# A change to a kernel

A Trainium2 kernel in raw Bass. Each change is traced through the code before it is run; then its result is given, and at the end why.

## The inputs

The reference program's inputs, by name, type and shape:

~~~text
x: float32 [64, 128, 256]
ctx_1024: float32 [64, 128, 256]
mask_BxS2_ik0: int32 [64, 128]
g_xattn: float32 [1]
g_ffn: float32 [1]
L0_xattn_Wq: float32 [256, 256]
L0_xattn_bq: float32 [256]
L0_xattn_Wk: float32 [256, 256]
L0_xattn_bk: float32 [256]
L0_xattn_Wv: float32 [256, 256]
L0_xattn_bv: float32 [256]
L0_ffn_Wg: float32 [8, 256]
L0_ffn_W1: float32 [8, 512, 256]
L0_ffn_W2: float32 [8, 256, 512]
L0_ffn_W3: float32 [8, 512, 256]
~~~

## The kernel

This version passes the check below. Parts that the changes do not touch are left out, as marked.

~~~python
from contextlib import ExitStack
import numpy as np
import concourse.bass as bass
from concourse import mybir
F32 = mybir.dt.float32
BF16 = mybir.dt.bfloat16
FP16 = mybir.dt.float16
F32R = mybir.dt.float32r
I32 = mybir.dt.int32
U32 = mybir.dt.uint32
ALU = mybir.AluOpType
ACT = mybir.ActivationFunctionType
AX_X = mybir.AxisListType.X
P = 128
D = 256
HEADS = 16
DH = 16
GB = 4
GT = GB * P
KD = D // P
VW = 32
# ... lines 22 to 24 left out
E = 8
F = 512
ROW = D + E
# ... lines 28 to 31 left out
MASK_ROW, MAX_ROW = SPLIT, SPLIT + 1
A_K, B_K = SPLIT + 1, SPLIT + 3
MAGIC = 1597463007.0
# ... lines 35 to 40 stand in the diff
    def back(self, n):
        return Batch(self.k, self.s - n, self.total)
    @property
    def ok(self):
        return not isinstance(self.k, int) or 0 <= 8 * self.k + self.s < self.total
    def times(self, n, more=0):
        return self.k * (8 * n) + (self.s * n + more)
    def turn(self, ring, n, more=0):
        return self.k * (8 // ring * n) + (self.s // ring * n + more)
    @property
    def tok(self):
        return self.k * (8 * P) + self.s * P
    @property
    def j(self):
        return self.s % GB
    @property
    def group(self):
        return Group(self.k, self.s // GB, self.total // GB)
class Group:
    def __init__(self, k, p, total):
        self.k, self.p, self.total = k + p // 2, p % 2, total
    def on(self, n):
        return Group(self.k, self.p + n, self.total)
    @property
    def ok(self):
        return not isinstance(self.k, int) or 0 <= 2 * self.k + self.p < self.total
    def times(self, n, more=0):
        return self.k * (2 * n) + (self.p * n + more)
    def turn(self, n, more=0):
        return self.k * n + more
# ... lines 71 to 76 stand in the diff
class Chain:
    def __init__(self, eng, sem, base=0, passed=None):
        self.eng, self.sem, self.base, self.n, self.passed = eng, sem, base, 0, passed
    def link(self, ins):
        ins.then_inc(self.sem, 1)
        self.n += 1
        self.eng.wait_ge(self.sem, self.base + self.n)
        if self.passed is not None and not isinstance(self.base, int):
            self.eng.sem_inc(self.passed, 1)
def attention(nc, ctx, w, x, ctx_t, mask, g_x, wq, bq, wk, bk, wv, bv, wg_t, out, rows, scores_t,
              mask_bias):
    n_tok = x.shape[0]
    NB = n_tok // P
    NG = NB // GB
    def sb(name, shape, dt=F32):
        return ctx.enter_context(nc.sbuf_tensor(name, shape, dt))
    def sem(name):
        return ctx.enter_context(nc.semaphore(name))
    def bank(name, dt=F32):
# ... lines 96 to 102 stand in the diff
    gx_raw, gx = sb("gx_raw", [P, 1]), sb("gx", [P, 1])
    mask_nat = sb("mask_nat", [NB, P], I32)
    bias_nat = sb("bias_nat", [NB, P], BF16)
    x_in = [sb(f"x_in{p}", [P, GB, D]) for p in range(2)]
    c_t = [sb(f"c_t{p}", [P, KD, GT]) for p in range(2)]
    mask_b = [sb(f"mask_b{p}", [P, GT], I32) for p in range(2)]
# ... lines 109 to 120 left out
    rden, o_n = sb("rden", [P, HEADS]), sb("o_n", [P, D])
    x_res = [sb(f"x_res{p}", [P, GB, D]) for p in range(2)]
    x2 = [sb(f"x2_{p}", [P, GB, D]) for p in range(2)]
    stats2 = sb("stats2", [P, 6])
    mv2 = [sb(f"mv2_{p}", [P, GB, 2]) for p in range(2)]
    v2, y2, t2 = sb("v2", [P, GB]), sb("y2", [P, GB]), sb("t2", [P, GB])
# ... lines 127 to 133 stand in the diff
    f_ps = bank("f_ps")
    m_ps = bank("m_ps")
    o_ps = bank("o_ps")
    s_wq, s_wk, s_wv, s_misc = sem("s_wq"), sem("s_wk"), sem("s_wv"), sem("s_misc")
    s_ones, s_zero, s_rows1 = sem("s_ones"), sem("s_zero"), sem("s_rows1")
# ... lines 139 to 150 left out
    mt_done, nhi_done, nmid_done = sem("mt_done"), sem("nhi_done"), sem("nmid_done")
# ... lines 152 to 155 left out
    xn2_done, xt2_done, xt2_out = sem("xn2_done"), sem("xt2_done"), sem("xt2_out")
    r_done, r_out, st_done, st_out = sem("r_done"), sem("r_out"), sem("st_done"), sem("st_out")
# ... lines 158 to 160 left out
    s_sc = sem("s_sc")
    def steps(eng, step):
# ... lines 163 to 165 left out
        with eng.Fori(2, NG // 2 - 1, 1) as k:
            for s in range(2 * GB):
                step(eng, Batch(k, s, NB))
        for g in range(NG - 2, NG + 4):
            for j in range(GB):
                step(eng, Batch(g // 2, 4 * (g % 2) + j, NB))
# ... lines 172 to 179 stand in the diff
            i, turn = (at - back) % len(O_USES), (at - back) // len(O_USES)
            (_, what, n) = O_USES[i]
            if what == "ot":
                use = Batch(g.k, 4 * g.p + n + 4 * turn, NB).back(4)
                if use.ok:
                    return wait(eng, ot_out, use.times(1, 1))
# ... lines 186 to 194 stand in the diff
            def load_const(dst, src, ready):
                sp.dma_start(dst, src).then_inc(ready, 16)
            def square(m):
                return m.rearrange("(k p) n -> p k n", p=P)
            def over_rows(v):
                return v.rearrange("(a n) -> a n", a=1).to_broadcast([P, v.shape[0]])
            def load_x(g):
                if g.ok:
                    wait(sp, s_xn, g.times(4, -4))
                    sp.sem_inc(passed, 1)
                    sp.dma_start(x_in[g.p][:], x[bass.ds(g.tok, GT), :].rearrange("(t p) d -> p t d", p=P)).then_inc(s_x[g.p], 16)
            def load_c(g):
                if g.ok:
                    wait(sp, f_done, g.times(8, -8))
                    sp.sem_inc(passed, 1)
                    wait(sp, f_free[1], g.times(4, -5))
                    sp.sem_inc(passed, 1)
                    sp.dma_start(c_t[g.p][:], ctx_t[:, bass.ds(g.tok, GT)].rearrange("(k p) t -> p k t", p=P)).then_inc(s_c[g.p], 16)
                    sp.dma_start(mask_b[g.p][:], mask.rearrange("b (a s) -> a (b s)", a=1)[:, bass.ds(g.tok, GT)].to_broadcast([P, GT])).then_inc(s_c[g.p], 16)
# ... lines 214 to 226 left out
            def stack_k(g):
# ... lines 228 to 230 left out
                sp.sem_inc(passed, 1)
                sp.dma_start(k_st[g.p][MASK_ROW:MASK_ROW + 1, :, :],
                             mask_bias[0:1, bass.ds(g.tok, GT)].unsqueeze(1).to_broadcast([1, HEADS, GT])).then_inc(s_k[g.p], 16)
# ... lines 234 to 238 left out
            def residual(g):
                if g.ok:
                    wait(sp, x2_done, g.times(4, -4))
                    sp.sem_inc(passed, 1)
                    sp.dma_start(x_res[g.p][:], x[bass.ds(g.tok, GT), :].rearrange("(t p) d -> p t d", p=P)).then_inc(s_res[g.p], 16)
            def max_rows(b):
                if b.ok:
                    sp.wait_ge(nmid_done, b.times(1, 1))
                    for i in range(2):
                        r = MAX_ROW + i
                        sp.dma_start(q_st[b.group.p][r:r + 1, :, b.j * P:(b.j + 1) * P], neg_m[b.s % 2][:, i, :]).then_inc(s_m[b.s % 2], 16)
            def store_x2(g):
                if g.ok:
                    sp.wait_ge(x2_done, g.times(4, 4))
                    sp.sem_inc(passed, 1)
                    sp.dma_start(out[bass.ds(g.tok, GT), :].rearrange("(t p) d -> p t d", p=P), x2[g.p][:]).then_inc(s_out[g.p], 16)
            def store_scores(g):
# ... lines 256 to 262 stand in the diff
                    sp.sem_inc(passed, 1)
                    sp.dma_start(rows[bass.ds(g.tok, GT), :].rearrange("(t p) d -> p t d", p=P), row[g.p][:]).then_inc(s_row[g.p], 16)
            load_x(Group(0, 0, NG))
            load_const(wq_sb[:], square(wq), s_wq)
            load_const(bq_sb[:], bq, s_wq)
# ... lines 268 to 275 left out
            for p in range(2):
                load_const(q_st[p][MASK_ROW:MASK_ROW + 1, :, :], ones_bf[:], s_rows1)
                for i in range(2):
                    load_const(k_st[p][MAX_ROW + i:MAX_ROW + i + 1, :, :], ones_bf[:], s_rows1)
            sp.wait_ge(s_bias, 1)
# ... lines 281 to 287 stand in the diff
            def step(sp, b):
                g = b.group
# ... lines 290 to 306 left out
            sp.wait_ge(s_sc, 16 * NG)
            sp.wait_ge(s_rows1, 16 * 6)
        @block.gpsimd
# ... lines 310 to 315 stand in the diff
                               pattern=[[-1, P]], channel_multiplier=1).then_inc(w["s_id"], 1)
            def rsqrt(c, var, v, y, t):
# ... lines 318 to 329 left out
            def ln1(g):
                if g.ok:
                    pool.wait_ge(s_mv1, g.times(4, 4))
                    wait(pool, s_xn, g.times(4))
                    pool.sem_inc(passed, 1)
                    scales(Chain(pool, s_ln1, g.times(LN_OPS), passed), mv1, v1, y1, t1, nm1)
            def ln2_scales(g):
                if g.ok:
                    pool.wait_ge(mv2_done, g.times(4, 4))
                    wait(pool, xn2_done, g.times(4))
                    pool.sem_inc(passed, 1)
                    scales(Chain(pool, ln2, g.times(LN_OPS), passed), mv2[g.p], v2, y2, t2, nm2)
            def split_q(g, m):
                if g.ok:
                    pool.wait_ge(q_mid, g.times(2, m + 1))
                    pool.tensor_tensor(q_part[:, LO, m, :], q_rest[:, m, :], q_part[:, MID, m, :], ALU.subtract).then_inc(q_lo, 1)
            def rest_k(g, m):
                if g.ok:
                    pool.wait_ge(k_hi, g.times(2, m + 1))
                    pool.tensor_tensor(k_rest[:, m, :], k_val[:, m, :], k_part[:, HI, m, :], ALU.subtract).then_inc(k_r, 1)
            def split_k(g, m):
                if g.ok:
                    pool.wait_ge(k_mid, g.times(2, m + 1))
                    pool.tensor_tensor(k_part[:, LO, m, :], k_rest[:, m, :], k_part[:, MID, m, :], ALU.subtract).then_inc(k_lo, 1)
# ... lines 354 to 375 left out
        def _(act):
# ... lines 377 to 389 left out
            def mid_q(g, m):
                if g.ok:
                    act.wait_ge(f_free[m], g.times(4, 2))
                    act.activation(q_part[:, MID, m, :], q_rest[:, m, :], ACT.Copy).then_inc(q_mid, 1)
            def hi_k(g, m):
                if g.ok:
# ... lines 396 to 399 left out
                    act.activation(k_part[:, HI, m, :], k_val[:, m, :], ACT.Copy).then_inc(k_hi, 1)
            def mid_k(g, m):
                if g.ok:
                    act.wait_ge(k_r, g.times(2, m + 1))
                    act.activation(k_part[:, MID, m, :], k_rest[:, m, :], ACT.Copy).then_inc(k_mid, 1)
# ... lines 405 to 419 left out
            def neg_hi(b):
                if b.ok:
                    act.wait_ge(mt_done, b.times(1, 1))
                    wait(act, s_m[b.s % 2], b.turn(2, 32))
                    act.activation(neg_m[b.s % 2][:, 0, :], m_ps[0:HEADS, 0:P], ACT.Copy, scale=-1.0).then_inc(nhi_done, 1)
            def pv_copy(b):
                if b.ok:
                    act.wait_ge(pv_done, b.times(1, 1))
                    wait(act, ot_done, b.times(1, -1))
                    act.activation(o_t[b.s % 2][:], pv_ps[:].rearrange("p (a s) -> p a s", s=P), ACT.Copy).then_inc(pv_out, 1)
# ... lines 430 to 436 left out
            def xt2_copy(g, k):
                if g.ok:
                    act.wait_ge(xt2_done, g.times(2, k + 1))
                    wait(act, r_done, g.times(1))
                    act.activation(xn2_t[:, k, :], o_ps[:], ACT.Copy).then_inc(xt2_out, 1)
            def router_out(g):
                if g.ok:
# ... lines 444 to 450 stand in the diff
            for k in range(KD):
                xn_t_out(g, k)
            for m in range(KD):
# ... lines 454 to 459 left out
            act.wait_ge(s_misc, 16 * 3)
            act.activation(gx[:], gx_raw[:], ACT.Tanh).then_inc(s_gx, 1)
            def step(act, b):
# ... lines 463 to 468 left out
                if b.j == 2:
                    hi_k(f, 0)
# ... lines 471 to 478 stand in the diff
                    normalise2(g.on(-2), (0, 1))
                if b.j == 3:
                    normalise(g.on(2), (0, 1))
                exp(b.back(2), 0)
                exp(b.back(2), 1)
# ... lines 484 to 494 left out
                    normalise2(g.on(-2), (2, 3))
                if b.j == 3:
# ... lines 497 to 502 stand in the diff
                    mid_k(f, 1)
            steps(act, step)
        @block.vector
        def _(dve):
            dve.memset(ones_bf[:], 1.0).then_inc(s_ones, 1)
            def stats(g, ts):
# ... lines 509 to 514 left out
                dve.wait_ge(s_st1, g.times(4, ts[-1] + 1))
                dve.sem_inc(passed, 1)
                for t in ts:
                    dve.bn_aggr(mv1[:, t, :], stats1[:, t, :]).then_inc(s_mv1, 1)
            def rest_q(g, m):
                if g.ok:
                    dve.wait_ge(q_hi, g.times(2, m + 1))
                    wait(dve, q_lo, g.times(2, m - 1))
                    dve.scalar_tensor_tensor(out=q_rest[:, m, :], in0=f_bank(g, m)[:], scalar=bq_sb[:, m:m + 1],
                                             in1=q_part[:, HI, m, :], op0=ALU.add, op1=ALU.subtract).then_inc(f_free[m], 1)
# ... lines 525 to 545 left out
                        wait(dve, mt_done, b.times(1, -1))
                    dve.tensor_reduce(m_sb[b.s % 2][:, 4 * q:4 * q + 4], a_ps[q % 2][:].rearrange("p (h s) -> p h s", s=P),
                                      AX_X, ALU.max).then_inc(max_done, 1)
# ... lines 549 to 555 stand in the diff
                    dve.scalar_tensor_tensor(out=neg_m[b.s % 2][:, 1, :], in0=m_ps[0:HEADS, 0:P], scalar=-1.0,
                                             in1=neg_m[b.s % 2][:, 0, :], op0=ALU.mult, op1=ALU.subtract).then_inc(nmid_done, 1)
            def finish(b):
# ... lines 559 to 579 left out
                dve.wait_ge(st2_done, b.times(1, 1))
                wait(dve, ln2, g.times(LN_OPS, -LN_OPS))
                dve.sem_inc(passed, 1)
# ... lines 583 to 589 stand in the diff
            dve.tensor_scalar(bias_nat[:], mask_nat[:], -1.0, MASKED, ALU.add, ALU.mult).then_inc(s_bias, 1)
            dve.wait_ge(s_wq, 32)
            for m in range(KD):
# ... lines 593 to 601 left out
            def step(dve, b):
                f = b.group.on(1)
                maximum(b, 0)
                if b.j == 1:
                    stats(b.group.on(2), range(GB))
                if b.j == 1:
                    rest_q(f, 0)
                if b.j == 2:
                    make_k(f, 0)
# ... lines 611 to 618 stand in the diff
                if b.j == 1:
                    rest_q(f, 1)
                if b.j == 2:
                    make_k(f, 1)
# ... lines 623 to 628 stand in the diff
            pe.wait_ge(w["s_id"], 2)
            def front(g, u):
# ... lines 631 to 641 left out
                if u < 2:
                    pe.wait_ge(s_xn, g.times(4, 4))
                    for t in range(GB):
                        mm = pe.transpose(ps[:, t * P:(t + 1) * P], xn[:, t, u * P:(u + 1) * P], ident[:])
                elif u < 6:
# ... lines 647 to 654 left out
                    for k in range(KD):
                        mm = pe.matmul(ps[:], wt[:, k, i * P:(i + 1) * P], src[:, k, :], start=(k == 0), stop=(k == KD - 1))
                else:
                    if isinstance(g.k, int):
                        pe.wait_ge(s_wv, 32)
                    for t in range(2):
                        tok = (2 * (u - 6) + t) * P
                        for k in range(KD):
                            mm = pe.matmul(ps[:, t * D:(t + 1) * D], c_t[g.p][:, k, tok:tok + P], wv_sb[:, k, :],
                                           start=(k == 0), stop=(k == KD - 1))
                mm.then_inc(f_done, 1)
            def scores(b, q):
# ... lines 667 to 673 left out
                for i in range(4):
                    h, tok = 4 * q + i, slice(b.j * P, (b.j + 1) * P)
                    mm = pe.matmul(a_ps[q % 2][:, i * P:(i + 1) * P], q_st[g.p][0:A_K, h, tok], k_st[g.p][0:A_K, h, tok],
                                   start=True, stop=True)
                mm.then_inc(a_done, 1)
            def scores_t_(b, q):
# ... lines 680 to 685 left out
                for i in range(4):
                    h, tok = 4 * q + i, slice(b.j * P, (b.j + 1) * P)
                    mm = pe.matmul(b_ps[q % 2][:, i * P:(i + 1) * P], k_st[g.p][0:B_K, h, tok], q_st[g.p][0:B_K, h, tok],
                                   start=True, stop=True)
                mm.then_inc(b_done, 1)
            def values(b, q):
                if not b.ok:
                    return
                if q == 0:
                    pe.wait_ge(f_free[1], b.group.times(4, 4))
                    pe.wait_ge(f_free[0], b.group.times(4, 4))
                    wait(pe, pv_out, b.times(1))
                pe.wait_ge(exp_done, b.times(4, q + 1))
                for i in range(4):
                    h = 4 * q + i
                    mm = pe.matmul(pv_ps[VW * i:VW * (i + 1), q * P:(q + 1) * P], v_aug[b.group.p][:, b.j, h, :],
# ... lines 702 to 727 stand in the diff
            def out_back(b):
                use = b.back(4)
                if use.ok:
                    o_free(pe, b.group, OT_AT, b.j)
                    pe.wait_ge(pv_out, use.times(1, 1))
                    for a in range(4):
                        mm = pe.transpose(o_ps[:, a * P:(a + 1) * P], o_t[use.s % 2][:, a, :], ident[:])
                    mm.then_inc(ot_done, 1)
            def xn2_back(g, k, at):
                if g.ok:
                    o_free(pe, *at)
                    pe.wait_ge(xn2_done, g.times(4, 4))
                    for t in range(GB):
                        mm = pe.transpose(o_ps[:, t * P:(t + 1) * P], row[g.p][:, t, k * P:(k + 1) * P], ident[:])
                    mm.then_inc(xt2_done, 1)
# ... lines 743 to 749 stand in the diff
                for q in range(4):
                    scores(b, q)
# ... lines 752 to 761 stand in the diff
                        max_t(b)
                    if (b.j, q) == (3, 0):
# ... lines 764 to 773 stand in the diff
CUTS = 3
BIG = 1e30
# ... lines 776 to 782 stand in the diff
    TP = 2 * T
    EP = E // 2
    def sb(name, shape, dt=F32):
        return ctx.enter_context(nc.sbuf_tensor(name, shape, dt))
    def sem(name):
        return ctx.enter_context(nc.semaphore(name))
    sc = sb("sc", [P, n_tok // CHUNKS])
    ts = sb("ts", [TP, EP, P])
    same, before, group = sb("same", [P, P]), sb("before", [TP, TP]), sb("group", [TP, TP])
# ... lines 792 to 817 left out
    s_sc, s_ts, s_e = sem("s_sc2"), sem("s_ts"), sem("s_e2")
# ... lines 819 to 821 left out
    s_found, s_side, s_th = sem("s_found"), sem("s_side"), sem("s_th")
    d = sem("d_chain")
# ... lines 824 to 833 stand in the diff
        v = same[:].rearrange("p (e c) -> p e c", c=CHUNKS)
        c.link(pool.affine_select(out=v, in_=v, compare_op=ALU.is_ge, fill=0.0, base=0,
                                  pattern=[[-CHUNKS, E], [0, CHUNKS]], channel_multiplier=1))
        c.link(pool.affine_select(out=v, in_=v, compare_op=ALU.is_ge, fill=0.0, base=CHUNKS - 1,
                                  pattern=[[CHUNKS, E], [0, CHUNKS]], channel_multiplier=-1))
# ... lines 839 to 868 left out
    def vector(dve):
        dve.wait_ge(s_sc, 16)
        dve.tensor_reduce(part_max[:], sc[:], AX_X, ALU.max).then_inc(s_pm, 1)
        dve.tensor_reduce(part_min[:], sc[:], AX_X, ALU.min).then_inc(s_pm, 1)
# ... lines 873 to 882 left out
        dve.sem_inc(s_thr, 1)
# ... lines 884 to 930 left out
        c.link(dve.tensor_tensor(by_pair[:], pair[:].unsqueeze(2).to_broadcast([P, EP, 2]),
                                 lo_hi[:].unsqueeze(1).to_broadcast([P, EP, 2]), ALU.mult))
# ... lines 933 to 939 stand in the diff
        c.link(dve.tensor_tensor(tied[:], ts[:], th[:, :, 0:1].to_broadcast(wide), ALU.is_ge))
        c.link(dve.tensor_tensor(tied[:], tied[:], above[:], ALU.subtract))
        c.link(dve.tensor_reduce(n_above[:], above[:], AX_X, ALU.add))
        for a in range(EP):
            ins = dve.tensor_tensor_scan(place[:, a, :], ones[:], tied[:, a, :], 0.0, ALU.mult, ALU.add)
            ins.then_inc(s_tie, 1)
        dve.wait_ge(s_tie, EP)
# ... lines 947 to 953 left out
        dve.wait_ge(s_sel, EP)
# ... lines 955 to 974 left out
        dve.wait_ge(s_pos, E * ST)
        dve.tensor_copy(idx_all[:], pos[:]).then_inc(s_pos, 1)
    def tensor(pe):
        pe.wait_ge(s_e, SEARCH_CONSTS)
        pe.wait_ge(s_pm, 2)
        for i, part in enumerate((part_max, part_min)):
            mm = pe.transpose(small_ps[0:1, i * P:(i + 1) * P], part[:], w["ident"][:])
        mm.then_inc(s_top_t, 1)
        pe.wait_ge(s_top, 2)
        pe.matmul(small_ps[:, 0:E], ones_row[:], top[:], start=True, stop=True)
        for i in range(2):
            mm = pe.matmul(small_ps[:, E + i:E + i + 1], spread[:, i, :], ones_row[:, 0:1], start=True, stop=True)
        mm.then_inc(s_top_b, 1)
# ... lines 988 to 994 left out
        pe.wait_ge(s_tie, EP)
        pe.matmul(small_ps[0:TP, 0:EP], group[:], n_above[:], start=True, stop=False)
        pe.matmul(small_ps[0:TP, 0:EP], before[:], place[:, :, P - 1], start=False, stop=True).then_inc(s_left, 1)
        pe.wait_ge(s_sel, EP)
        pe.matmul(small_ps[0:TP, 0:EP], before[:], count[:, :, P - 1], start=True, stop=True).then_inc(s_start, 1)
        for n in range(E * ST):
            e, st = n // ST, n % ST
# ... lines 1002 to 1009 left out
def experts(nc, ctx, w, rows, g_f, w1_t, w3_t, w2_t, out, sh):
    CAP = out.shape[0] // E
    ST = CAP // P
    HT = max(1, CAP // 512)
    SPAN = CAP // HT
    TT = SPAN // P
    FT = F // P
    def sb(name, shape, dt=F32):
        return ctx.enter_context(nc.sbuf_tensor(name, shape, dt))
    def sem(name):
        return ctx.enter_context(nc.semaphore(name))
    gf_raw, gf, ones = sb("gf_raw", [P, 1]), sb("gf", [P, 1]), sb("ones3", [P, P])
    w1 = [sb(f"w1_{p}", [P, KD, F]) for p in range(2)]
    w3 = [sb(f"w3_{p}", [P, KD, F]) for p in range(2)]
    w2 = [sb(f"w2_{p}", [P, FT, D]) for p in range(2)]
# ... lines 1025 to 1028 left out
    w_hi = [[sb(f"w{i}_hi{p}", [P, KD, F], F32R) for i in (1, 3)] + [sb(f"w2_hi{p}", [P, FT, D], F32R)] for p in range(2)]
    w_lo = [[sb(f"w{i}_lo{p}", [P, KD, F], F32R) for i in (1, 3)] + [sb(f"w2_lo{p}", [P, FT, D], F32R)] for p in range(2)]
# ... lines 1031 to 1043 left out
    w_hi_done, w_lo_done, x_hi_done = sem("w_hi_done"), sem("w_lo_done"), sem("x_hi_done")
    s_idx_add = sem("s_idx_add")
    t_done, t_out = sem("t_done"), sem("t_out")
# ... lines 1047 to 1052 stand in the diff
    TRANS = KD * HT
    HID = HT * FT
    TRANS_AT = {0: 0, 2: 1, 3: 2, 5: 3}
    SPLIT_AT = {1: 0, 3: 1, 5: 2}
    class Expert:
        def __init__(self, k, p):
            self.k, self.p = k + p // 2, p % 2
        def on(self, n):
            return Expert(self.k, self.p + n)
        @property
        def ok(self):
            return not isinstance(self.k, int) or 0 <= 2 * self.k + self.p < E
        def times(self, n, more=0):
# ... lines 1066 to 1071 stand in the diff
        with eng.Fori(1, E // 2 - 1, 1) as k:
            for p in range(2):
                step(Expert(k, p))
        for p in range(2):
            step(Expert(E // 2 - 1, p))
    def sync(sp):
        sp.dma_start(gf_raw[:], g_f.rearrange("(a n) -> a n", a=1).to_broadcast([P, 1])).then_inc(s_g, 16)
# ... lines 1079 to 1085 stand in the diff
                view = src.rearrange("e (k p) n -> p e k n", p=P)
                view = view[:, i] if isinstance(i, int) else view[:, bass.ds(i, 1)].rearrange("p e k n -> p (e k) n")
                sp.dma_start(dst[e.p][:], view).then_inc(s_w[e.p], 16)
        load(Expert(0, 0))
        load(Expert(0, 1))
        over(sp, lambda e: load(e.on(2)))
        for p in range(2):
            sp.wait_ge(s_w[p], 48 * E // 2)
    def gpsimd(pool):
        def gather(e):
            if not e.ok:
                return
            wait(pool, s_idx, e.times(1, 1))
            wait(pool, t_done, e.times(TRANS, -TRANS))
            wait(pool, s_raw, e.times(1, -1))
            pool.sem_inc(passed, 1)
            for st in range(ST):
                pool.indirect_dma_start(xg[e.p][:, st, :], None, rows[:, :],
                                        bass.IndirectOffsetOnAxis(ap=idx[e.p][:, st:st + 1], axis=0)).then_inc(s_xg[e.p], 16)
        def add(e):
            for st in range(ST):
                wait(pool, s_add[st], e.times(16))
            pool.wait_ge(s_idx_add, e.times(1, 1))
            for st in range(ST):
                pool.wait_ge(y_out, e.times(ST, st + 1))
# ... lines 1111 to 1131 stand in the diff
            pool.wait_ge(s_add[st], 16 * E)
    def scalar(act):
        act.wait_ge(s_g, 16)
# ... lines 1135 to 1140 left out
        def silu(e, n):
            act.wait_ge(h1_done, e.times(HID, n + 1))
            wait(act, hid_lo_done, e.times(HID, n - 3))
            act.activation(act_h[n % 4][:], h1_ps[n % 2][:, 0:SPAN], ACT.Silu).then_inc(silu_done, 1)
        def product_hi(e, n):
            act.wait_ge(hid_done, e.times(HID, n + 1))
            if n % FT == 0:
                wait(act, y_done, e.times(ST, (n // FT + 1) * TT - ST))
            act.activation(hid_hi[n // FT][:, n % FT, :], act_h[n % 4][:], ACT.Copy).then_inc(hid_hi_done, 1)
        def y_copy(e, st):
            act.wait_ge(y_done, e.times(ST, st + 1))
            act.wait_ge(s_wt, e.times(1, 1))
            wait(act, s_add[st], e.times(16))
            act.activation(y[st][:], y_ps[st % 2][:, 0:D], ACT.Copy, scale=weight[e.p][:, st:st + 1]).then_inc(y_out, 1)
        def weights_hi(e, i):
            if e.ok:
                act.wait_ge(s_w[e.p], e.turn(48, 48))
                if i < 2:
                    wait(act, h3_done, e.times(HID, -HID))
                else:
                    wait(act, y_done, e.times(ST, -ST))
                act.activation(w_hi[e.p][i][:], (w1, w3, w2)[i][e.p][:], ACT.Copy).then_inc(w_hi_done, 1)
        def tokens_hi(e, i):
            if e.ok:
                k, h = i % KD, i // KD
                act.wait_ge(t_done, e.times(TRANS, i + 1))
                wait(act, h3_done, e.times(HID, -HID))
                act.activation(x_hi[e.p][:, k, h * SPAN:(h + 1) * SPAN], t_ps[i % 2][:, 0:SPAN], ACT.Copy).then_inc(x_hi_done, 1)
# ... lines 1169 to 1187 left out
    def vector(dve):
# ... lines 1189 to 1192 left out
        def list_of(e):
            if e.ok:
                wait(dve, s_xg[e.p], e.turn(16 * ST))
                dve.sem_inc(passed, 1)
                dve.tensor_copy(idx[e.p][:], tiles_of(e)).then_inc(s_idx, 1)
        def list_to_add(e):
            for st in range(ST):
                wait(dve, s_add[st], e.times(16, -16))
            dve.sem_inc(passed, 1)
            dve.tensor_copy(idx_add[e.p][:], tiles_of(e)).then_inc(s_idx_add, 1)
        def raw(e):
            if e.ok:
# ... lines 1205 to 1207 left out
                dve.tensor_copy(top_e[:], neg_top[:, i:i + 1] if isinstance(i, int) else neg_top[:, bass.ds(i, 1)]).then_inc(s_inv, 1)
# ... lines 1209 to 1218 left out
        def tokens_lo(e, i):
            if e.ok:
                k, h = i % KD, i // KD
                dve.wait_ge(x_hi_done, e.times(TRANS, i + 1))
                wait(dve, h3_done, e.times(HID, -HID))
# ... lines 1224 to 1229 stand in the diff
            dve.tensor_tensor(act_h[n % 4][:], act_h[n % 4][:], h3_ps[n % 2][:, 0:SPAN], ALU.mult).then_inc(hid_done, 1)
        def product_lo(e, n):
            dve.wait_ge(hid_hi_done, e.times(HID, n + 1))
            if n % FT == 0:
                wait(dve, y_done, e.times(ST, (n // FT + 1) * TT - ST))
            dve.tensor_tensor(hid_lo[n // FT][:, n % FT, :], act_h[n % 4][:], hid_hi[n // FT][:, n % FT, :].bitcast(F32),
                              ALU.subtract).then_inc(hid_lo_done, 1)
        dve.wait_ge(s_pos, E * ST + 1)
# ... lines 1238 to 1240 left out
        def step(e):
            list_of(e.on(1))
            for n in range(HID):
                gate(e, n)
                if n > 0:
# ... lines 1246 to 1251 stand in the diff
            for i in range(TRANS):
                tokens_lo(e.on(1), i)
        over(dve, step)
    def tensor(pe):
        pe.wait_ge(s_one, 1)
        pe.wait_ge(s_pos, E * ST)
        def transposes(e, i):
            if e.ok:
# ... lines 1260 to 1263 left out
                for t in range(TT):
                    mm = pe.transpose(t_ps[i % 2][:, t * P:(t + 1) * P], xg[e.p][:, h * TT + t, k * P:(k + 1) * P], w["ident"][:])
                mm.then_inc(t_done, 1)
# ... lines 1267 to 1271 left out
        def products(ps, e, i, f, h):
            passes = [(w_, x_, k) for k in range(KD) for w_, x_ in ((w_hi, x_hi), (w_hi, x_lo), (w_lo, x_hi))]
            for n, (w_, x_, k) in enumerate(passes):
                mm = pe.matmul(ps[:, 0:SPAN], w_[e.p][i][:, k, f], x_[e.p][:, k, h * SPAN:(h + 1) * SPAN],
                               start=(n == 0), stop=(n == len(passes) - 1))
            return mm
# ... lines 1278 to 1284 stand in the diff
            wait(pe, hid_done, e.times(HID, n - 1))
            products(h3_ps[n % 2], e, 1, f, h).then_inc(h3_done, 1)
# ... lines 1287 to 1293 stand in the diff
            passes = [(h_, w_, f) for f in range(FT) for h_, w_ in ((hid_hi, w_hi), (hid_hi, w_lo), (hid_lo, w_hi))]
            for n, (h_, w_, f) in enumerate(passes):
                mm = pe.matmul(y_ps[st % 2][:, 0:D], h_[h][:, f, t], w_[e.p][2][:, f, :], start=(n == 0), stop=(n == len(passes) - 1))
            mm.then_inc(y_done, 1)
        first = Expert(0, 0)
        for i in range(TRANS):
            transposes(first, i)
        def step(e):
# ... lines 1302 to 1305 left out
            for st in range(ST):
                down(e, st)
                if st in TRANS_AT:
                    transposes(e.on(1), TRANS_AT[st])
        over(pe, step)
    return {"sync": sync, "gpsimd": gpsimd, "scalar": scalar, "vector": vector, "tensor": tensor}
# ... lines 1312 to 1318 stand in the diff
             "s_id": whole.enter_context(nc.semaphore("s_id")),
             "passed": whole.enter_context(nc.semaphore("passed"))}
        with ExitStack() as ctx:
            attention(nc, ctx, w, x, ctx_t, mask, g_x, wq, bq, wk, bk, wv, bv, wg_t, out, rows, scores_t, mask_bias)
        with ExitStack() as ctx:
            choose_and_run(nc, ctx, w, rows, scores_t, g_f, w1_t, w3_t, w2_t, out)
def choose_and_run(nc, ctx, w, rows, scores_t, g_f, w1_t, w3_t, w2_t, out):
    tiles = out.shape[0] // P
    share = {
        "banks": [ctx.enter_context(nc.psum_tensor(f"bank{i}", [P, 512], F32)) for i in range(8)],
        "idx_all": ctx.enter_context(nc.sbuf_tensor("idx_all", [P, tiles], U32)),
        "idx": [ctx.enter_context(nc.sbuf_tensor(f"idx{p}", [P, tiles // E], U32)) for p in range(2)],
        "neg_top": ctx.enter_context(nc.sbuf_tensor("neg_top", [P, E], F32)),
        "s_idx": ctx.enter_context(nc.semaphore("s_idx")),
        "s_pos": ctx.enter_context(nc.semaphore("s_pos")),
# ... lines 1334 to 1381 left out
def kernel(**inputs):
    import concourse.bacc as bacc
    from concourse.bass_utils import run_bass_kernel_spmd
    shape = inputs["x"].shape
# ... lines 1386 to 1395 left out
~~~

## The check

Each version is built for the chip and then run in the instruction-level simulator with its race detector on. The run must end, and the outputs must be finite and agree with the reference within bounds. A version can fail by a data race, a semaphore race, a deadlock, NaN or inf, wrong values, a read of memory that it has not written, or a refusal by the build. The simulator fills memory that was never written with NaN and refuses most reads of bytes that still belong to an earlier tile.

## Change 1, to the kernel above

~~~diff
--- before.py
+++ after.py
@@ -35,6 +35,7 @@
 Q_SENT, K_SENT = 16 * 6, 16 * 7
 LN_OPS = 16
 OT_AT = 2
+R_AT, ST_AT = P, 2 * P
 class Batch:
     def __init__(self, k, s, total):
         self.k, self.s, self.total = k + s // 8, s % 8, total
@@ -71,6 +72,9 @@
     @property
     def tok(self):
         return self.k * (2 * GT) + self.p * GT
+    @property
+    def tile(self):
+        return self.k * (2 * P) + self.p * P
 def wait(eng, sem, value):
     if not isinstance(value, int) or value > 0:
         eng.wait_ge(sem, value)
@@ -96,7 +100,7 @@
         return ctx.enter_context(nc.psum_tensor(name, [P, 512], dt))
     ident, passed = w["ident"], w["passed"]
     wq_sb, wk_sb, wv_sb = sb("wq_sb", [P, KD, D]), sb("wk_sb", [P, KD, D]), sb("wv_sb", [P, KD, D])
-    wg_sb = sb("wg_sb", [P, KD, E])
+    wg_sb = sb("wg_sb", [P, KD, VW])
     bq_sb, bk_sb = sb("bq_sb", [P, KD]), sb("bk_sb", [P, KD])
     bv_sb = sb("bv_sb", [P, D])
     ones_bf = sb("ones_bf", [HEADS, GT], BF16)
@@ -127,7 +131,7 @@
     nm2 = sb("nm2", [P, GB])
     row = [sb(f"row{p}", [P, GB, ROW]) for p in range(2)]
     xn2_t = sb("xn2_t", [P, KD, GT])
-    s_t = sb("s_t", [E, GT])
+    s_t = sb("s_t", [P, P])
     a_ps = [bank(f"a_ps{i}") for i in range(2)]
     b_ps = [bank(f"b_ps{i}") for i in range(2)]
     pv_ps = bank("pv_ps")
@@ -172,8 +176,8 @@
     def f_bank(g, i):
         return m_ps if i == 1 and isinstance(g.k, int) and g.k == 0 and g.p == 0 else f_ps
     O_USES = sorted([((j, OT_AT), "ot", j) for j in range(GB)]
-                    + [((3, 0), "xt", 0), ((0, 0), "xt", 1), ((1, 0), "r", 0), ((2, 0), "st", 0)])
-    O_LAG = {("xt", 0): 2, ("xt", 1): 3, ("r", 0): 3, ("st", 0): 3}
+                    + [((3, 0), "xt", 0), ((0, 0), "xt", 1)])
+    O_LAG = {("xt", 0): 2, ("xt", 1): 3}
     def o_free(eng, g, q, j):
         at = [x[0] for x in O_USES].index((j, q))
         for back in range(1, 4 * len(O_USES)):
@@ -186,9 +190,7 @@
             else:
                 use = g.on(turn - O_LAG[what, n])
                 if use.ok:
-                    if what == "xt":
-                        return wait(eng, xt2_out, use.times(2, n + 1))
-                    return wait(eng, r_out if what == "r" else st_out, use.times(1, 1))
+                    return wait(eng, xt2_out, use.times(2, n + 1))
     with nc.Block() as block:
         @block.sync
         def _(sp):
@@ -256,7 +258,7 @@
                 if g.ok:
                     sp.wait_ge(r_out, g.times(1, 1))
                     sp.sem_inc(passed, 1)
-                    sp.dma_start(scores_t[:, bass.ds(g.tok, GT)], s_t[:]).then_inc(s_sc, 16)
+                    sp.dma_start(scores_t[:, bass.ds(g.tile, P)], s_t[:]).then_inc(s_sc, 16)
             def store_rows(g):
                 if g.ok:
                     sp.wait_ge(st_out, g.times(1, 1))
@@ -281,7 +283,8 @@
             sp.dma_start(mask_bias.rearrange("a (b s) -> (a b) s", s=P), bias_nat[:]).then_inc(s_bias_st, 16)
             sp.wait_ge(s_bias_st, 16)
             stack_q(Group(0, 0, NG))
-            load_const(wg_sb[:], square(wg_t), s_misc)
+            sp.wait_ge(s_zero, 3)
+            load_const(wg_sb[:, :, 0:E], square(wg_t), s_misc)
             load_const(gx_raw[:], over_rows(g_x), s_misc)
             load_c(Group(0, 1, NG))
             stack_k(Group(0, 0, NG))
@@ -310,6 +313,7 @@
         def _(pool):
             for p in range(2):
                 pool.memset(v_aug[p][:], 0.0).then_inc(s_zero, 1)
+            pool.memset(wg_sb[:], 0.0).then_inc(s_zero, 1)
             pool.memset(ident[:], 0.0).then_inc(w["s_id"], 1)
             pool.wait_ge(w["s_id"], 1)
             pool.affine_select(out=ident[:], in_=ident[:], compare_op=ALU.not_equal, fill=1.0, base=0,
@@ -444,7 +448,7 @@
                     act.wait_ge(r_done, g.times(1, 1))
                     wait(act, s_sc, g.times(16))
                     wait(act, st_done, g.times(1))
-                    act.activation(s_t[:], o_ps[0:E, :], ACT.Copy).then_inc(r_out, 1)
+                    act.activation(s_t[:], m_ps[:, R_AT:R_AT + P], ACT.Copy).then_inc(r_out, 1)
             act.wait_ge(s_wq, 32)
             g = Group(0, 0, NG)
             normalise(g, range(GB))
@@ -471,8 +475,6 @@
                 neg_hi(b.back(1))
                 if b.j == 0:
                     xt2_copy(g.on(-3), 1)
-                if b.j == 1:
-                    router_out(g.on(-3))
                 if b.j == 3:
                     xt2_copy(g.on(-2), 0)
                 if b.j == 2:
@@ -497,6 +499,8 @@
                     normalise(g.on(2), (2, 3))
                 exp(b.back(2), 2)
                 pv_copy(b.back(3))
+                if b.j == 0:
+                    router_out(g.on(-3))
                 if b.j == 1:
                     mid_q(f, 1)
                 if b.j == 2:
@@ -549,7 +553,8 @@
             def row_scores(g):
                 if g.ok:
                     dve.wait_ge(st_done, g.times(1, 1))
-                    dve.tensor_copy(row[g.p][:, :, D:ROW], o_ps[:, 0:GB * E].rearrange("p (t e) -> p t e", e=E)).then_inc(st_out, 1)
+                    dve.tensor_copy(row[g.p][:, :, D:ROW],
+                                    m_ps[:, ST_AT:ST_AT + P].rearrange("p (t e) -> p t e", e=VW)[:, :, 0:E]).then_inc(st_out, 1)
             def neg_mid(b):
                 if b.ok:
                     dve.wait_ge(nhi_done, b.times(1, 1))
@@ -583,7 +588,7 @@
                 dve.bn_aggr(mv2[g.p][:, b.j, :], stats2[:]).then_inc(mv2_done, 1)
             g = Group(0, 0, NG)
             stats(g, range(GB))
-            dve.wait_ge(s_zero, 2)
+            dve.wait_ge(s_zero, 3)
             for p in range(2):
                 dve.memset(v_aug[p][:, :, :, DH:DH + 1], 1.0).then_inc(s_zero, 1)
             dve.wait_ge(s_misc, 16)
@@ -611,8 +616,6 @@
                 if b.j == 3:
                     make_v(f, 0)
                 neg_mid(b.back(1))
-                if b.j == 2:
-                    row_scores(b.group.on(-3))
                 maximum(b, 1)
                 maximum(b, 2)
                 finish(b.back(4))
@@ -623,6 +626,8 @@
                 if b.j == 3:
                     make_v(f, 1)
                 maximum(b, 3)
+                if b.j == 1:
+                    row_scores(b.group.on(-3))
             steps(dve, step)
         @block.tensor
         def _(pe):
@@ -702,26 +707,36 @@
                                    p_t[b.s % 2][:, h, :], start=True, stop=True)
                 if q == 3:
                     mm.then_inc(pv_done, 1)
-            def router(g, at):
-                if g.ok:
-                    o_free(pe, *at)
+            def m_free(b):
+                use = Batch(b.k, b.s, NB).back(1)
+                if use.ok:
+                    pe.wait_ge(nmid_done, use.times(1, 1))
+            def router(g, b):
+                if g.ok:
                     pe.wait_ge(xt2_out, g.times(2, 2))
+                    wait(pe, st_out, g.times(1))
+                    m_free(b)
                     for k in range(KD):
-                        mm = pe.matmul(o_ps[0:E, :], wg_sb[:, k, :], xn2_t[:, k, :], start=(k == 0), stop=(k == KD - 1))
+                        for t in range(GB):
+                            mm = pe.matmul(m_ps[VW * t:VW * (t + 1), R_AT:R_AT + P], wg_sb[:, k, :], xn2_t[:, k, t * P:(t + 1) * P],
+                                           start=(k == 0), stop=(k == KD - 1))
                     mm.then_inc(r_done, 1)
-            def scores_back(g, at):
-                if g.ok:
-                    o_free(pe, *at)
+            def scores_back(g, b):
+                if g.ok:
                     pe.wait_ge(r_out, g.times(1, 1))
                     pe.sem_inc(passed, 1)
-                    for t in range(GB):
-                        mm = pe.transpose(o_ps[:, t * E:(t + 1) * E], s_t[:, t * P:(t + 1) * P], ident[0:E, 0:E])
-                    mm.then_inc(st_done, 1)
+                    m_free(b)
+                    pe.transpose(m_ps[:, ST_AT:ST_AT + P], s_t[:], ident[:]).then_inc(st_done, 1)
             def max_t(b):
-                use = b.back(1)
+                use, g = b.back(1), b.group.on(-3)
                 if use.ok:
                     if isinstance(use.k, int) and use.k + use.s == 0:
                         pe.wait_ge(f_free[1], 4)
+                    if b.j == 1 and g.ok:
+                        pe.wait_ge(r_out, g.times(1, 1))
+                        pe.sem_inc(passed, 1)
+                    if b.j == 2 and g.ok:
+                        pe.wait_ge(st_out, g.times(1, 1))
                     wait(pe, nmid_done, use.times(1))
                     pe.wait_ge(max_done, use.times(4, 4))
                     pe.transpose(m_ps[0:HEADS, 0:P], m_sb[use.s % 2][:], ident[:]).then_inc(mt_done, 1)
@@ -743,7 +758,7 @@
             for u in range(8):
                 front(Group(0, 0, NG), u)
             pe.wait_ge(s_rows1, 16 * 6)
-            pe.wait_ge(s_zero, 4)
+            pe.wait_ge(s_zero, 5)
             pe.wait_ge(s_misc, 16 * 3)
             def step(pe, b):
                 g = b.group
@@ -752,10 +767,13 @@
                     if q == OT_AT:
                         out_back(b)
                     scores_t_(*((b.back(2), q - 1) if q else (b.back(3), 3)))
-                    if q == 1:
-                        values(b.back(3), 0)
-                    if q >= 1:
-                        values(b.back(3), q)
+                    if q == 2:
+                        for i in range(4):
+                            values(b.back(3), i)
+                        if b.j == 0:
+                            router(g.on(-3), b)
+                        if b.j == 1:
+                            scores_back(g.on(-3), b)
                     if q in (0, 2):
                         front(g.on(1), 2 * b.j + q // 2)
                     if q == 0:
@@ -764,10 +782,6 @@
                         xn2_back(g.on(-2), 0, (g, q, b.j))
                     if (b.j, q) == (0, 0):
                         xn2_back(g.on(-3), 1, (g, q, b.j))
-                    if (b.j, q) == (1, 0):
-                        router(g.on(-3), (g, q, b.j))
-                    if (b.j, q) == (2, 0):
-                        scores_back(g.on(-3), (g, q, b.j))
             steps(pe, step)
 CHUNKS = P // E
 ROUNDS = 14
@@ -776,7 +790,7 @@
 SEARCH_CONSTS = 4 + CUTS + 4
 SEL_CONSTS = SEARCH_CONSTS + 17
 def select(nc, ctx, w, scores_t, sh):
-    n_tok = scores_t.shape[1]
+    n_tok = scores_t.shape[1] * GB
     CAP = n_tok // E
     ST = CAP // P
     T = n_tok // P
@@ -824,10 +838,12 @@
     s_tie, s_left, s_sel, s_start, s_hot = sem("s_tie"), sem("s_left"), sem("s_sel"), sem("s_start"), sem("s_hot")
     s_pick = sem("s_pick")
     def sync(sp):
-        sp.dma_start(sc[:], scores_t.rearrange("e (c n) -> (e c) n", c=CHUNKS)).then_inc(s_sc, 16)
-        by_tile = scores_t.rearrange("(a b) (t s) -> b t a s", b=2, s=P)
+        by_expert = scores_t.rearrange("(t e) (c s) -> e c t s", e=VW, s=P)
+        sp.dma_start(sc[:].rearrange("p (t s) -> p t s", s=P), by_expert[0:E].rearrange("e c t s -> (e c) t s")).then_inc(s_sc, 16)
+        by_tile = scores_t.rearrange("(t a b) (c s) -> b t c a s", a=VW // 2, b=2, s=P)
         for b in range(2):
-            sp.dma_start(ts[b * T:(b + 1) * T, :, :], by_tile[b]).then_inc(s_ts, 16)
+            for t in range(GB):
+                sp.dma_start(ts[b * T + t:(b + 1) * T:GB, :, :], by_tile[b, t, :, 0:EP, :]).then_inc(s_ts, 16)
     def gpsimd(pool):
         c = Chain(pool, s_e)
         c.link(pool.memset(same[:], 1.0))
@@ -933,7 +949,7 @@
         dve.wait_ge(s_th, 1)
         dve.tensor_copy(th[:], tot_ps[0:TP, 0:2 * EP].rearrange("p (a i) -> p a i", i=2)).then_inc(s_th, 1)
         c = Chain(dve, d)
-        dve.wait_ge(s_ts, 32)
+        dve.wait_ge(s_ts, 16 * 2 * GB)
         dve.wait_ge(s_th, 2)
         wide = [TP, EP, P]
         c.link(dve.tensor_tensor(above[:], ts[:], th[:, :, 1:2].to_broadcast(wide), ALU.is_ge))
@@ -1047,6 +1063,7 @@
     s_raw, s_es, z_done, s_inv, s_wt = sem("s_raw"), sem("s_es"), sem("z_done"), sem("s_inv"), sem("s_wt")
     h1_done, h3_done, silu_done, hid_done = sem("h1_done"), sem("h3_done"), sem("silu_done"), sem("hid_done")
     hid_hi_done, hid_lo_done = sem("hid_hi_done"), sem("hid_lo_done")
+    w_lo_first = sem("w_lo_first")
     y_done, y_out = sem("y_done"), sem("y_out")
     s_add = [sem(f"s_add{i}") for i in range(ST)]
     passed = w["passed"]
@@ -1066,6 +1083,12 @@
             return self.k * (2 * n) + (self.p * n + more)
         def turn(self, n, more=0):
             return self.k * n + more
+    def weights_split(eng, e, n):
+        if e.ok:
+            if isinstance(e.k, int) and e.k == 0 and e.p == 0:
+                eng.wait_ge(w_lo_first, n)
+            else:
+                eng.wait_ge(w_lo_done, e.times(3, n - 3))
     def over(eng, step):
         for p in range(2):
             step(Expert(0, p))
@@ -1079,7 +1102,7 @@
         def load(e):
             if not e.ok:
                 return
-            wait(sp, w_lo_done, e.times(3, -3))
+            weights_split(sp, e.on(-2), 3)
             sp.sem_inc(passed, 1)
             i = e.times(1)
             for dst, src, n in ((w1, w1_t, F), (w3, w3_t, F), (w2, w2_t, D)):
@@ -1111,21 +1134,14 @@
                 pool.sem_inc(passed, 1)
                 pool.indirect_dma_start(out[:, :], bass.IndirectOffsetOnAxis(ap=idx_add[e.p][:, st:st + 1], axis=0),
                                         y[st][:], None, compute_op=ALU.add).then_inc(s_add[st], 16)
-        def weights_lo(e):
-            if e.ok:
-                for i, w_raw in enumerate((w1, w3, w2)):
-                    pool.wait_ge(w_hi_done, e.times(3, i + 1))
-                    if i < 2:
-                        wait(pool, h3_done, e.times(HID, -HID))
-                    else:
-                        wait(pool, y_done, e.times(ST, -ST))
-                    pool.tensor_tensor(w_lo[e.p][i][:], w_raw[e.p][:], w_hi[e.p][i][:].bitcast(F32), ALU.subtract).then_inc(w_lo_done, 1)
         pool.memset(ones[:], 1.0).then_inc(s_one, 1)
-        weights_lo(Expert(0, 0))
-        gather(Expert(0, 0))
+        first = Expert(0, 0)
+        for i, w_raw in enumerate((w1, w3, w2)):
+            pool.wait_ge(w_hi_done, i + 1)
+            pool.tensor_tensor(w_lo[first.p][i][:], w_raw[first.p][:], w_hi[first.p][i][:].bitcast(F32), ALU.subtract).then_inc(w_lo_first, 1)
+        gather(first)
         def step(e):
             gather(e.on(1))
-            weights_lo(e.on(1))
             add(e)
         over(pool, step)
         for st in range(ST):
@@ -1224,6 +1240,15 @@
                 cols = slice(h * SPAN, (h + 1) * SPAN)
                 dve.tensor_tensor(x_lo[e.p][:, k, cols], t_ps[i % 2][:, 0:SPAN], x_hi[e.p][:, k, cols].bitcast(F32),
                                   ALU.subtract).then_inc(t_out, 1)
+        def weights_lo(e, i):
+            if e.ok:
+                dve.wait_ge(w_hi_done, e.times(3, i + 1))
+                if i < 2:
+                    wait(dve, h3_done, e.times(HID, -HID))
+                else:
+                    wait(dve, y_done, e.times(ST, -ST))
+                w_raw = (w1, w3, w2)[i]
+                dve.tensor_tensor(w_lo[e.p][i][:], w_raw[e.p][:], w_hi[e.p][i][:].bitcast(F32), ALU.subtract).then_inc(w_lo_done, 1)
         def gate(e, n):
             dve.wait_ge(h3_done, e.times(HID, n + 1))
             dve.wait_ge(silu_done, e.times(HID, n + 1))
@@ -1246,6 +1271,8 @@
                     product_lo(e, n - 1)
                 if n == 1:
                     weights(e)
+                if n - 1 in SPLIT_AT:
+                    weights_lo(e.on(1), SPLIT_AT[n - 1])
             product_lo(e, HID - 1)
             list_to_add(e)
             raw(e.on(1))
@@ -1278,7 +1305,7 @@
         def hidden(e, n):
             h, f = n // FT, slice((n % FT) * P, (n % FT + 1) * P)
             if n == 0:
-                pe.wait_ge(w_lo_done, e.times(3, 2))
+                weights_split(pe, e, 2)
                 pe.wait_ge(t_out, e.times(TRANS, TRANS))
             wait(pe, silu_done, e.times(HID, n - 1))
             products(h1_ps[n % 2], e, 0, f, h).then_inc(h1_done, 1)
@@ -1287,7 +1314,7 @@
         def down(e, st):
             h, t = st // TT, slice((st % TT) * P, (st % TT + 1) * P)
             pe.wait_ge(hid_lo_done, e.times(HID, (h + 1) * FT))
-            pe.wait_ge(w_lo_done, e.times(3, 3))
+            weights_split(pe, e, 3)
             if st == 0:
                 pe.wait_ge(s_inv, e.times(2, 2))
             wait(pe, y_out, e.times(ST, st - 1))
@@ -1312,7 +1339,7 @@
 def build(nc, x, ctx_t, mask, g_x, g_f, wq, bq, wk, bk, wv, bv, wg_t, w1_t, w3_t, w2_t, out):
     n_tok = x.shape[0]
     rows = nc.dram_tensor("rows_scratch", (n_tok, ROW), F32, kind="Internal").ap()
-    scores_t = nc.dram_tensor("scores_scratch", (E, n_tok), F32, kind="Internal").ap()
+    scores_t = nc.dram_tensor("scores_scratch", (P, n_tok // GB), F32, kind="Internal").ap()
     mask_bias = nc.dram_tensor("mask_scratch", (1, n_tok), BF16, kind="Internal").ap()
     with ExitStack() as whole:
         w = {"ident": whole.enter_context(nc.sbuf_tensor("ident", [P, P], F32)),
~~~

### Trace

1. Inventory in diff order.
- `R_AT`, `ST_AT` = 128, 256: columns of a bank. `Group.tile` = 128·g.
- `wg_sb` [P,2,8]→[P,2,32]; `s_t` [8,512]→[128,128].
- `O_USES` drops "r" and "st"; `o_free` simplified.
- `store_scores` writes `scores_t[:, g.tile:+P]`. `wg_sb` is zeroed on pool (`s_zero`), and its load waits `s_zero` 3.
- ACT `router_out` reads `m_ps` at the end of j=0. DVE `row_scores` reads `m_ps` at the end of j=1. `s_zero` constants become 3 and 5.
- PE: `router`, `scores_back` and `m_free` on `m_ps`; new waits in `max_t`; all `values` at q=2.
- `select`: DRAM views of `sc` and `ts`, eight `ts` DMAs, wait 128.
- `experts`: `w_lo_first`, `weights_split`, and `weights_lo` moved from pool to DVE. Scratch shape (P, n_tok//4).

2. Sizes. `TRANS_AT` holds four entries, so KD·HT = 4, HT = 2, CAP = 1024, n_tok = 8192, NG = 16, T = 64, HID = 8, ST = 8. SBUF: `wg_sb` grows 192 B per partition, `s_t` shrinks 1536 B. Space closes.

3. `s_zero`. Pool issues three memsets with no wait before them: value 3. DVE waits 3, then adds two: 5. Can the new sp wait for 3 be met by DVE's increments? No, DVE adds only after it has seen 3. The DMA into `wg_sb[:, :, 0:E]` thus follows the memset, and PE waits 5 and `s_misc` 48. Columns 8..31 are zeros, so no NaN enters the padded rows.

4. Router arithmetic. `m_ps[32t:32t+32, 128:256]` gets four column tiles, k=0 for t=0..3, then k=1. Does `start` of t=1 spoil t=0's open sum? The Trainium skill's PSUM page says `first_mm` clears bits over the bank times the written 32-partition quadrants only. Each t is its own quadrant, and k=1 finds its bits set. The sums are right.

5. `s_t` row 32t+e, column s is token 512g+128t+s. The transpose gives column 32t+e on partition s; `row_scores` takes e<8 of each 32, giving [128,4,8] for `row[..., 256:264]`. All 128 partitions and columns were written. `s_t` reuse: `router_out` waits `s_sc` 16g and `st_done` g, covering the DMA and the transpose.

6. Bank `m_ps`, where engines must not meet. Take b=16 (g=4, router group 1). Step 16 q=0: `max_t` writes batch 15. Then ACT `neg_hi(15)` and DVE `neg_mid(15)` read. Router at q=2 waits `nmid_done` ≥ 16, so both have read (`neg_mid` waits nhi). It also waits `st_out` ≥ 1, covering group 0's row read. ACT `router_out` reads next. Step 17: `max_t` waits `r_out` ≥ 2 before writing. DVE `neg_mid(16)` comes only after `mt_done`, so after the ACT read. `scores_back` waits `nmid_done` ≥ 17. DVE `row_scores` reads; step 18's `max_t` waits `st_out` ≥ 2, and ACT `neg_hi(17)` waits that transpose. No two engines overlap.

7. The ends. First router: group 3, b=12, `st_out` value 0, no wait. Last router: group 18, b=72; `m_free` skips as batch 71 is not ok, but the last max is batch 63, whose read was waited for at b=64. Between groups 15..18 router waits `st_out` and `scores_back` waits `r_out`. Front's one use of `m_ps` is group 0, closed by `f_free[1]` ≥ 4.

8. Deadlock in the attention loop? At j=0 the router needs xt copies 2g+2: `xn2_back(…,1)` was issued at q=0, and its ACT copy precedes exp 0. `r_out` stands behind exp 2 (PE q=3) and `pv_copy` (PE q=2), both before step 17's `max_t`. At j=1 `m_free` needs DVE past `rest_q(f,0)`, fed by front u=2 at q=0. `row_scores` stands behind `maximum(b,3)` and `rest_q(f,1)`, fed by q=3 scores and front u=3, before j=2. No cycle here.

9. `values` at q=2 now needs exp quarter 3 of b-3 instead of quarter 2. Its scores were written at q=0. Its ACT call is in left-out lines; it must precede `pv_copy`, and nothing printed before exp 1 depends on PE work after q=2, since `scores_t_(b-2,1)` precedes `values`. The printed lines give no cycle. `pv_ps` reuse keeps `wait(pe, pv_out, …)`; reads of `p_t` and `v_aug` finish no later than before in program order.

10. `o_ps`. New order: (0,0) xt1, (0,2), (1,2), (2,2) ot, (3,0) xt0, (3,2) ot. For xt0 the predecessor is ot of j=2; for ot3 it is xt0, whose lag 2 matches `xn2_back(g.on(-2), 0)`; xt1 lag 3 matches. `xn2_t` reuse still waits `r_done`. Consistent.

11. `select`. `sc`: e stride 32 rows is t's; within `by_expert` e steps 2048 elements and c steps 128 with 16 values, so (e c) merges to 128. Partition (e,c) holds tokens 512c..512c+511, in the old order. `ts`: row 32t+2a+b, partition 64b+t+4c, tile 4c+t, expert 2a+b, as before. Slice 3:64:4 has 16 entries, 67:128:4 too. Is a partition step of 4 legal? The compute-engine rule asks for one row; for DMA the skill's DMA page bars partition steps in non-leading dims only, and here it is dim 0. Eight DMAs write disjoint partitions, and 128 is the full count.

12. `w_lo_first` and `w_lo_done`. Pool adds 3 to the first only; DVE adds 3 per expert from 1, so expert e is done at 3e. `weights_split(e, n)` waits 3e+n-3: expert 1, n=2 gives 2; n=3 gives 3; expert 7 gives 21. `load` of expert 2 waits `w_lo_first` 3; load of 3 waits 3; load of 7 waits 15. Experts 0 and 1 wait on nothing. Each semaphore has one incrementing engine.

13. DVE `weights_lo` at n=2, 4, 6, all under HID = 8, so all three parts run. Overwriting parity: `h3_done` 8e and `y_done` 8e cover expert e-1, and for expert 2 they follow PE's `w_lo_first` waits, ordering pool's old write. The `w_hi_done` producer sits in left-out ACT lines; the needed loads wait only for expert e-1's split, done a DVE step earlier. Operands are SBUF, both starting at partition 0; DVE already writes F32R in `x_lo`. No circle is seen.

14. Weighing: no fault was found. The riskiest new access is the router's write into `m_ps`, shared with the max transposes; `m_free` before it and the `r_out`/`st_out` waits in `max_t` after it close it. Residual doubt lies in left-out ACT placement and in the strided-partition DMA. The forecast is a pass.

Verdict before the run: it passes the check (chance of passing: 82 in 100).

### Result

The version passed the check. It also gave the right result on a Trainium2 chip.

## Why change 1 passed

A near version failed with a semaphore race:

~~~text
SemaphoreRace: DVE (I-8799) increments semaphore 197:w_lo_done from 3 to 4 and is not ordered after SP (I-7109)'s wait for it >= 3, which can be met by Pool (I-7231) (incremented it to 3) and also by this update: on hardware the wait may pass after either.
~~~

From that version to this one:

~~~diff
--- before.py
+++ after.py
@@ -1064,4 +1064,5 @@
     h1_done, h3_done, silu_done, hid_done = sem("h1_done"), sem("h3_done"), sem("silu_done"), sem("hid_done")
     hid_hi_done, hid_lo_done = sem("hid_hi_done"), sem("hid_lo_done")
+    w_lo_first = sem("w_lo_first")
     y_done, y_out = sem("y_done"), sem("y_out")
     s_add = [sem(f"s_add{i}") for i in range(ST)]
@@ -1083,4 +1084,10 @@
         def turn(self, n, more=0):
             return self.k * n + more
+    def weights_split(eng, e, n):
+        if e.ok:
+            if isinstance(e.k, int) and e.k == 0 and e.p == 0:
+                eng.wait_ge(w_lo_first, n)
+            else:
+                eng.wait_ge(w_lo_done, e.times(3, n - 3))
     def over(eng, step):
         for p in range(2):
@@ -1096,5 +1103,5 @@
             if not e.ok:
                 return
-            wait(sp, w_lo_done, e.times(3, -3))
+            weights_split(sp, e.on(-2), 3)
             sp.sem_inc(passed, 1)
             i = e.times(1)
@@ -1132,5 +1139,5 @@
         for i, w_raw in enumerate((w1, w3, w2)):
             pool.wait_ge(w_hi_done, i + 1)
-            pool.tensor_tensor(w_lo[first.p][i][:], w_raw[first.p][:], w_hi[first.p][i][:].bitcast(F32), ALU.subtract).then_inc(w_lo_done, 1)
+            pool.tensor_tensor(w_lo[first.p][i][:], w_raw[first.p][:], w_hi[first.p][i][:].bitcast(F32), ALU.subtract).then_inc(w_lo_first, 1)
         gather(first)
         def step(e):
@@ -1299,5 +1306,5 @@
             h, f = n // FT, slice((n % FT) * P, (n % FT + 1) * P)
             if n == 0:
-                pe.wait_ge(w_lo_done, e.times(3, 2))
+                weights_split(pe, e, 2)
                 pe.wait_ge(t_out, e.times(TRANS, TRANS))
             wait(pe, silu_done, e.times(HID, n - 1))
@@ -1308,5 +1315,5 @@
             h, t = st // TT, slice((st % TT) * P, (st % TT + 1) * P)
             pe.wait_ge(hid_lo_done, e.times(HID, (h + 1) * FT))
-            pe.wait_ge(w_lo_done, e.times(3, 3))
+            weights_split(pe, e, 3)
             if st == 0:
                 pe.wait_ge(s_inv, e.times(2, 2))
~~~

The change moves the splits of experts 1 to 7 from Pool to DVE and leaves expert 0's on Pool, so the count of finished splits could come from two engines. `weights_split` keeps this right: expert 0 is waited for on `w_lo_first`, which only Pool increments. Later experts use `eng.wait_ge(w_lo_done, e.times(3, n - 3))`, which only DVE increments, and in its own order.

In the near version both engines raised `w_lo_done`. The message names DVE's step from 3 to 4 against SP's wait for at least 3, which Pool's update to 3 can also meet. That wait is likely `load` of expert 2, from `e.times(3, -3)`. DVE's first split can run once `hidden` of expert 0 has begun, and its wait on `w_lo_done` asked for only two of Pool's three parts. As far as the waits prove, Pool's two and DVE's one could then make 3 while Pool still read raw `w2`. By the same reckoning SP could overwrite it, and `down` could read an unfinished `w_lo`. That damage is not run.

The deciding rule comes from the message: an increment that a wait does not count, and by which it can also be met, must be ordered after the wait or after the increments that the wait counts. On `m_ps`, the other new risk, `m_free` and the `r_out` and `st_out` waits in `max_t` keep PE apart from the readers, as the skill's PSUM page requires.

The trace in hindsight. The forecast was right. Step 12 decided the near fault: it counted both semaphores and found one incrementing engine for each. Step 6 closed the bank risk.

Step 13 has a false clause. Its e is the expert of the DVE step, which splits expert e+1, so "`h3_done` 8e and `y_done` 8e cover expert e-1" is right: that is the last user of the parity. "the needed loads wait only for expert e-1's split, done a DVE step earlier": the load of expert e+1 does wait through `e.on(-2)` for expert e-1, but that split was done in DVE step e-2, two steps earlier. The conclusion survives.

Steps 9 and 13 rested on left-out ACT lines. The result settles those placements for this build, and the chip run also settles the `ts` DMAs with a partition step of 4.

To carry over. When part of a repeated job moves to another engine, list every incrementer of its completion semaphore and check whether an increment that a wait does not count is ordered neither after the wait nor after the increments that the wait counts. If there is one, give each engine's share its own semaphore and recount every wait, the load's included.
